# A change to a kernel

A Trainium2 kernel in raw Bass. Each change is traced through the code before it is run; then its result is given, and at the end why.

## The inputs

From the reference program:

~~~python
kernel_name = 'mk_prb_d1_jaxref_r4_d96c4e'
~~~

The reference program's inputs, by name, type and shape:

~~~text
L0_attn_x: float32 [8, 512, 256]
L0_attn_Wg: float32 [256, 256]
L0_attn_bg: float32 [256]
L0_attn_Wv: float32 [256, 256]
L0_attn_bv: float32 [256]
L0_attn_Wd: float32 [256, 256]
L0_attn_bd: float32 [256]
L0_ffn_Wg: float32 [8, 256]
L0_ffn_bg: float32 [8]
L0_ffn_bias: float32 [8]
L0_ffn_W1: float32 [8, 1024, 256]
L0_ffn_b1: float32 [8, 1024]
L0_ffn_W2: float32 [8, 256, 1024]
L0_ffn_b2: float32 [8, 256]
L0_ffn_Ws1: float32 [1024, 256]
L0_ffn_bs1: float32 [1024]
L0_ffn_Ws2: float32 [256, 1024]
L0_ffn_bs2: float32 [256]
~~~

## The kernel

This version passes the check below. Parts that the changes do not touch are left out, as marked.

~~~python
from contextlib import ExitStack, contextmanager
import concourse.bass as bass
from concourse import mybir
F32, F16, I32, U32 = mybir.dt.float32, mybir.dt.float16, mybir.dt.int32, mybir.dt.uint32
ALU, ACT, AX = mybir.AluOpType, mybir.ActivationFunctionType, mybir.AxisListType
RMAX, RADD = bass.bass_isa.ReduceOp.max, bass.bass_isa.ReduceOp.add
P = 128
SEQS, SEQ, D, H, E = 8, 512, 256, 1024, 8
TOKENS = SEQS * SEQ
# ... lines 10 to 17 stand in the diff
GATES = 3 * D
GCOL = GATES + E
XSCALE = 256.0
TOP = 2.0 ** 14
EXPONENT = 0x7F800000
EPS = 1e-5
SATURATED = 17.5
RING = 4
AHEAD = 3
PROJ = 6
EVENTS = PROJ + 2 * KH
EV_A, H_A, S_A = SEQS * EVENTS, SEQS * 2 * KH, 2 * SEQS
PER = 54
NPAR = 12
class Tally:
    def __init__(self, eng, sem):
        self.eng, self.sem, self.base, self.k = eng, sem, 0, 0
    def mark(self, ins):
        ins.then_inc(self.sem, 1)
        self.k += 1
    def settle(self):
        self.eng.wait_ge(self.sem, self.base + self.k)
    @contextmanager
    def loop(self, trips, per):
        start = self.k
        assert not self.base
        with self.eng.Fori(0, trips) as i:
            self.base, self.k = i * per + start, 0
            yield i
            assert self.k == per, self.k
        self.base, self.k = 0, start + trips * per
def layer(nc, x, w1, w2, gates, b1, b2, gbias, sbias, out):
    ctx = ExitStack()
    with ctx:
        def sb(name, shape, dt):
            return ctx.enter_context(nc.sbuf_tensor(name, shape, dt))
        def sem(name):
            return ctx.enter_context(nc.semaphore(name))
        xhl_dram = nc.dram_tensor("xhl_rows", (TOKENS + ROWS, 2 * D), F16, kind="Internal").ap()
# ... lines 57 to 69 stand in the diff
        before = sb("before", [P, P], F16)
        ones = sb("ones", [P, P], F16)
# ... lines 72 to 84 stand in the diff
        xt = [arena[:, 2048 + i * 1024:3072 + i * 1024] for i in range(2)]
        acc = arena[:, 4096:5120]
        sg = [arena[:, 5120 + i * 512:5632 + i * 512] for i in range(2)]
        tv = [arena[:, 6144 + i * 512:6656 + i * 512] for i in range(2)]
        dec = arena[:, 7168:7680]
# ... lines 90 to 96 stand in the diff
        at = last + 2 * KD * GCOL
        xhl = W[:, at:at + 4 * SEQ].rearrange("p (t n) -> p t n", t=TPB)
        xs = W[:, at + 4 * SEQ:at + 8 * SEQ].bitcast(F32)
        assert at + 8 * SEQ <= NW * WSET
        early = W[:, (NW - 2) * WSET:(NW - 1) * WSET].bitcast(F32)
        def landing(n, l):
            return early[:, l * HALF:(l + 1) * HALF] if isinstance(n, int) and n == 1 else stage[l][:, :]
        stats = small[:, 0:24].rearrange("p (t n) -> p t n", t=TPB)
        mv = small[:, 24:32].rearrange("p (t n) -> p t n", t=TPB)
        ve, rs, neghalf, half = small[:, 32:36], small[:, 36:40], small[:, 40:44], small[:, 44:46]
# ... lines 107 to 112 left out
        count = small[:, 124:132]
        count_i, pad_i = small[:, 132:140].bitcast(I32), small[:, 140:148].bitcast(I32)
        pad, pad_end, room = small[:, 148:156], small[:, 156:164], small[:, 164:172]
# ... lines 116 to 122 left out
        scratch_a, scratch_p = small[:, 228:229], small[:, 230:232]
        def table(a, b):
            return rt[:, a:b].rearrange("p (t e) -> p t e", e=E)
        z, eq, key, z2, pos, desc = (table(i * 32, i * 32 + 32) for i in range(6))
# ... lines 127 to 136 stand in the diff
        ps_t = bank[6]
        ps_t16 = ps_t[:, :].bitcast(F16)
        ps_l = bank[7]
        x_in = [sem(f"x_in{i}") for i in range(2)]
        w_in = [sem(f"w_in{i}") for i in range(2)]
        early_in = [sem(f"early_in{i}") for i in range(2)]
        gate_in, tab_in, bs2_in = sem("gate_in"), sem("tab_in"), sem("bs2_in")
        const_ok = sem("const_ok")
        spare_ok = sem("spare_ok")
        spare_out = sem("spare_out")
        stage_used = [sem(f"stage_used{i}") for i in range(2)]
        gw_ok = sem("gw_ok")
        ssq_ok, norm_ok, scale_ok, whi_ok = sem("ssq_ok"), sem("norm_ok"), sem("scale_ok"), sem("whi_ok")
        var_ok, rs_ok, xs_ok, xhi_ok, xhl_ok = (sem(n) for n in ("var_ok", "rs_ok", "xs_ok", "xhi_ok", "xhl_ok"))
        bias_ok = sem("bias_ok")
        b1_ok, iota_ok, bias_half = sem("b1_ok"), sem("iota_ok"), sem("bias_half")
        xhl_out = sem("xhl_out")
        xT_ps, xT_ok = sem("xT_ps"), sem("xT_ok")
        logit_ps, top_ok, tanh_ok, mask_ok, rank_ps = (
            sem(n) for n in ("logit_ps", "top_ok", "tanh_ok", "mask_ok", "rank_ps"))
        place_ok, entry_ok = sem("place_ok"), sem("entry_ok")
        list_out = [sem(f"list_out{i}") for i in range(2)]
        ev_ps, ev_act = sem("ev_ps"), sem("ev_act")
        hhl_ok, y_ps, y_ok = sem("hhl_ok"), sem("y_ps"), sem("y_ok")
# ... lines 161 to 170 stand in the diff
        block = ctx.enter_context(nc.Block())
        x_v = x.rearrange("(b t p) d -> b p t d", t=TPB, p=P)
        xhl_v = xhl_dram[0:TOKENS].rearrange("(b t p) d -> b p t d", t=TPB, p=P)
        out_v = out[0:TOKENS].rearrange("(b t p) d -> b p t d", t=TPB, p=P)
        w1_v = w1.rearrange("e (c p) h -> e p c h", p=P)
        w2_v = w2.rearrange("e (j p) d -> e p j d", p=P)
        def chunks(ap, n):
            return ap.rearrange("p (t n) -> p t n", t=n)
        @block.sync
        def _(sp):
            def load_x(b):
                sp.dma_start(chunks(xt[b % 2], TPB), x_v[b]).then_inc(x_in[b % 2], 16)
# ... lines 183 to 186 left out
            sp.dma_start(chunks(graw, KD), gates.rearrange("(c p) n -> p c n", p=P)).then_inc(gate_in, 16)
            load_w(0, 0)
            load_w(1, 0)
            sp.dma_start(PT[:, :, 4:NPAR], b1).then_inc(tab_in, 16)
            sp.dma_start(gb, gbias[0].partition_broadcast(P)).then_inc(tab_in, 16)
            sp.dma_start(gb2, gbias[1].partition_broadcast(P)).then_inc(tab_in, 16)
            sp.dma_start(sbt, sbias).then_inc(tab_in, 16)
            sp.dma_start(bs2[:, :], b2[0].partition_broadcast(P)).then_inc(bs2_in, 16)
# ... lines 195 to 197 left out
            sp.wait_ge(spare_ok, 2)
            list_v = list_dram.rearrange("(b r) c -> b (r c)", r=ROWS)
            sp.dma_start(list_v[0:P], spare).then_inc(spare_out, 16)
            sp.dma_start(list_v[P:LIST // ROWS], spare[0:LIST // ROWS - P]).then_inc(spare_out, 16)
            sp.dma_start(xhl_dram[TOKENS:].rearrange("(p t) d -> p (t d)", t=2),
                         zeros.bitcast(F16)).then_inc(spare_out, 16)
            sp.dma_start(out[TOKENS:].rearrange("(p t) d -> p (t d)", t=2), zeros).then_inc(spare_out, 16)
            def store_xhl(b):
                sp.wait_ge(xhl_ok, b + 1)
                sp.dma_start(xhl_v[b], xhl).then_inc(xhl_out, 16)
            def store_base(b):
                sp.wait_ge(y_ok, 2 * b + 2 + 2)
                sp.dma_start(out_v[b], chunks(acc, TPB)).then_inc(o_out, 16)
            def next_weights(n):
                for l in range(2):
                    sp.wait_ge(stage_used[l], n if n > 2 else 1)
                    load_w(l, n)
            store_xhl(0)
            for b in range(SEQS):
# ... lines 217 to 220 left out
                if b + 2 < SEQS:
                    sp.wait_ge(r_ok, 2 * b + 2)
                    load_x(b + 2)
                if b + 1 < SEQS:
                    store_xhl(b + 1)
                if b == SEQS - 1:
                    sp.wait_ge(route_ok, 1)
                    for u in range(2):
# ... lines 229 to 258 stand in the diff
            own = Tally(pool, pool_own)
            def made(ins):
                own.mark(ins)
            made(pool.memset(neghalf, -0.5))
            made(pool.memset(half, 0.5))
            made(pool.memset(ident[:, :], 0.0))
            made(pool.memset(identf[:, :], 0.0))
# ... lines 266 to 268 left out
            for m in (ident, identf):
                pool.affine_select(out=m[:, :], in_=m[:, :], compare_op=ALU.not_equal, fill=1.0, base=0,
                                   pattern=[[-1, P]], channel_multiplier=1).then_inc(const_ok, 1)
            pool.affine_select(out=before[:, :], in_=before[:, :], compare_op=ALU.is_ge, fill=1.0, base=0,
                               pattern=[[-1, P]], channel_multiplier=1).then_inc(const_ok, 1)
# ... lines 274 to 276 left out
            def norms(n):
# ... lines 278 to 282 left out
                pool.tensor_tensor(out=norm[:, 0:2], in0=total, in1=half, op=ALU.pow).then_inc(norm_ok, 1)
# ... lines 284 to 295 left out
            def add_bias(b):
                v = chunks(xt[b % 2], TPB)
                pool.tensor_tensor(out=v, in0=v, in1=bs2[:, :].unsqueeze(1).to_broadcast([P, TPB, D]),
                                   op=ALU.add).then_inc(bias_ok, 1)
# ... lines 300 to 306 left out
            def scatter(b):
# ... lines 308 to 310 left out
                for c in range(2 * TPB):
                    pool.indirect_dma_start(
                        list_dram, bass.IndirectOffsetOnAxis(ap=place[u][:, c:c + 1], axis=0),
                        entry[u][:, 2 * c:2 * c + 2], None).then_inc(list_out[u], 16)
            rstd(0)
            norms(0)
            made(pool.iota(spare.rearrange("p (r c) -> p r c", c=2)[:, :, 0], pattern=[[1, ROWS]], base=TOKENS,
                           channel_multiplier=0))
# ... lines 319 to 325 stand in the diff
            x_low(0)
            pool.wait_ge(b1_ok, 1)
            made(pool.partition_all_reduce(b1red, b1max, P, RMAX))
            own.settle()
# ... lines 330 to 333 left out
            for b in range(SEQS):
                if b + 2 < NW:
                    norms(b + 2)
                if b + 1 < SEQS:
                    rstd(b + 1)
                    x_low(b + 1)
                    add_bias(b + 1)
                    low_second(b + 1)
                scatter(b)
                if b + 1 < SEQS:
# ... lines 344 to 389 stand in the diff
            def squares(n, l, part):
                if part == 0:
                    if isinstance(n, int) and n < 2:
                        act.wait_ge((w_in, early_in)[n][l], 16)
# ... lines 394 to 398 left out
                ins = A(W[:, bass.ds(o, HALF // 2)], landing(n, l)[:, part * HALF // 2:(part + 1) * HALF // 2],
                        ACT.Square, accum_out=ssq[:, 2 * l + part:2 * l + part + 1])
                if (l, part) == (1, 1):
                    ins.then_inc(ssq_ok, 1)
            def high_part(n, l, part):
# ... lines 404 to 407 left out
                ins = A(W[:, bass.ds(o, HALF // 2)], landing(n, l)[:, part * HALF // 2:(part + 1) * HALF // 2],
                        ACT.Copy, scale=scl[:, l:l + 1])
                if part:
                    ins.then_inc(whi_ok, 1)
            def x_high(b):
                act.wait_ge(xs_ok, b + 1)
                A(xhl[:, :, 0:D], chunks(xs, TPB), ACT.Copy).then_inc(xhi_ok, 1)
            def x_T(b, u, i):
                act.wait_ge(xT_ps, b * 2 + i + 1)
                A(xT[u][:, 2 * i:2 * i + 2, :], chunks(ps_t16, 2), ACT.Copy).then_inc(xT_ok, 1)
            def score(b):
                act.wait_ge(top_ok, b + 1)
                A(top_t, small[:, 200:208], ACT.Tanh, scale=0.5).then_inc(tanh_ok, 1)
            def projection(b, u, i):
                ch, g = divmod(i, 3)
                act.wait_ge(ev_ps, b * EVENTS + i + 1)
# ... lines 424 to 427 left out
                A((sg[ch], tv[ch], dec)[g], ps_e[(2 * u + i) % RING][:, :], ACT.Tanh,
                  bias=sbt[:, 2 * g + ch:2 * g + ch + 1], scale=(a_half, a_gate, a_half)[g]).then_inc(ev_act, 1)
            def gelu(ev, m, i, k, p):
                act.wait_ge(ev_ps, ev + 1)
# ... lines 432 to 440 stand in the diff
                    if not last_:
                        if i in (2, 3):
                            high_part(b + 1, 0, i - 2)
                if last_:
                    act.wait_ge(xhl_out, 16 * SEQS)
                for i in range(2 * KH):
                    gelu(b * EVENTS + PROJ + i, b * 2 * KH + i, i, 2 * u + PROJ + i, PT[:, 0, :])
                    if not last_:
                        if i == 0:
                            act.wait_ge(xhl_out, b * 16 + 16)
# ... lines 451 to 454 left out
                            x_T(b + 1, 1 - u, (i - 8) // 2)
                        if 11 <= i < 15 and more_weights:
                            squares(b + 2, (i - 11) // 2, (i - 11) % 2)
                    elif i < 4:
# ... lines 459 to 466 stand in the diff
            act.nop().then_inc(ev_act, RING)
            act.wait_ge(gate_in, 16)
            for part in range(2):
                c = slice(part * GCOL, (part + 1) * GCOL)
                A(gw_flat[:, 0, c], graw[:, c], ACT.Square, accum_out=ssq[:, part:part + 1])
            A(ssq[:, 2:4], graw[:, 0:2], ACT.Square).then_inc(ssq_ok, 1)
            x_high(0)
            act.wait_ge(scale_ok, 1)
            A(gw_flat[:, 0, :], graw, ACT.Copy, scale=scl[:, 0:1]).then_inc(whi_ok, 1)
# ... lines 476 to 488 left out
            with act.Fori(0, SEQS // 2 - 2) as it:
                for v in range(2):
                    sequence(it * 2 + 1 + v, (1 + v) % 2)
            sequence(SEQS - 3, 1)
# ... lines 493 to 519 stand in the diff
            V = nc.vector
            def seq(ins):
                own.mark(ins)
                own.settle()
            def scales(n):
                dve.wait_ge(norm_ok, 1 if n is None else n + 2)
                seq(V.tensor_scalar(norm[:, 2:3], norm[:, 0:1], 16.0,
# ... lines 527 to 532 left out
                if n is None:
                    own.mark(V.tensor_scalar(a_gate, inv[:, 0:1], 1.0 / XSCALE, None, ALU.mult))
                    V.tensor_scalar(a_half, inv[:, 0:1], 0.5 / XSCALE, None, ALU.mult).then_inc(scale_ok, 1)
# ... lines 536 to 540 left out
                V.tensor_tensor(PT[:, bass.ds(n, 1), 2:3].squeeze(1), inv[:, 1:2], inv[:, 2:3],
                                ALU.mult).then_inc(scale_ok, 1)
            def low_part(n, l, part):
# ... lines 544 to 546 left out
                ins = V.scalar_tensor_tensor(out=W[:, bass.ds(o + HALF, HALF // 2)],
# ... lines 548 to 550 left out
                if part:
                    ins.then_inc(stage_used[l], 1)
            def variances(b, u):
# ... lines 554 to 561 left out
                V.tensor_scalar(ve.unsqueeze(2), mv[:, :, 1:2], EPS, XSCALE ** -2, ALU.add,
                                ALU.mult).then_inc(var_ok, 1)
            def normed(b, u):
                dve.wait_ge(rs_ok, b + 1)
                for t in range(TPB):
                    ins = V.tensor_scalar(xs[:, t * D:(t + 1) * D], xt[u][:, t * D:(t + 1) * D], mv[:, t, 0:1],
                                          rs[:, t:t + 1], ALU.subtract, ALU.mult)
                ins.then_inc(xs_ok, 1)
            def scan_input(b, ch):
                dve.wait_ge(ev_act, b * EVENTS + 3 * ch + 3 + RING)
# ... lines 572 to 574 left out
            def scan(ch):
                own.settle()
                V.tensor_tensor_scan(tv[ch], dec, sg[ch], 0.0, ALU.mult, ALU.add).then_inc(scan_ok, 1)
            def residual(b, u, i):
                dve.wait_ge(scanT_ps, b * 2 + i + 1 + 2)
                c = slice(i * 512, (i + 1) * 512)
                V.scalar_tensor_tensor(out=acc[:, c], in0=ps_t[:, :], scalar=0.5, in1=xt[u][:, c], op0=ALU.mult,
                                       op1=ALU.add).then_inc(r_ok, 1)
            def shared_result(b, i):
                dve.wait_ge(y_ps, (b * 2 + i + 1) * KH + RING)
                c = slice(i * 512, (i + 1) * 512)
                V.scalar_tensor_tensor(out=acc[:, c], in0=ps_y[i][:, :], scalar=PT[:, 0, 2:3], in1=acc[:, c],
                                       op0=ALU.mult, op1=ALU.add).then_inc(y_ok, 1)
            def best_two(b, part):
# ... lines 589 to 600 left out
                else:
# ... lines 602 to 607 left out
                    else:
                        V.tensor_tensor(mask.rearrange("p (t e) -> p t e", e=E), oh[:, 0], oh[:, 1],
                                        ALU.add).then_inc(top_ok, 1)
            def places(b, u):
# ... lines 612 to 621 left out
                V.tensor_scalar(v, top_t.unsqueeze(2), 0.5, 0.5, ALU.mult, ALU.add).then_inc(place_ok, 1)
            def split_h(ev, m, i, p):
                dve.wait_ge(ev_act, ev + 1 + RING)
                dve.wait_ge(y_ps, m + 1)
                hi, lo, v = hhl[i % RING][:, 0, :], hhl[i % RING][:, 1, :], h32[i % RING]
                seq(V.tensor_scalar(hi, v, p[:, 1:2], None, ALU.mult))
                V.scalar_tensor_tensor(out=lo, in0=v, scalar=p[:, 1:2], in1=hi, op0=ALU.mult,
                                       op1=ALU.subtract).then_inc(hhl_ok, 1)
            def sequence(b, u, first=False, last_=False):
# ... lines 631 to 643 left out
                for i in range(2 * KH):
# ... lines 645 to 653 left out
                    if i == 4 and not first:
                        dve.wait_ge(o_out, b * 16)
# ... lines 656 to 659 left out
                    if 11 <= i < 16 and not last_:
                        best_two(b + 1, i - 11)
                    if i == 3 and last_:
                        dve.wait_ge(stage_used[1], NW - 1)
                        scales(NW - 1)
# ... lines 665 to 695 stand in the diff
            V.engine_nop().then_inc(hhl_ok, RING)
            for e in range(E):
                own.mark(V.memset(desc[:, :, e], float(E - e)))
                own.mark(V.memset(ebase[:, e:e + 1], float(e * TOKENS)))
                own.mark(V.memset(carry[:, e:e + 1], float(e * TOKENS)))
            own.mark(V.memset(one, 1.0))
            own.mark(V.memset(scratch, 0.0))
# ... lines 703 to 709 left out
            V.scalar_tensor_tensor(out=gw_flat[:, 1, :], in0=graw, scalar=scl[:, 0:1], in1=gw_flat[:, 0, :],
                                   op0=ALU.mult, op1=ALU.subtract).then_inc(gw_ok, 1)
            dve.wait_ge(tab_in, 64)
            V.tensor_reduce(b1max, PT[:, :, 4:NPAR], AX.X, ALU.max, apply_absolute_value=True).then_inc(b1_ok, 1)
# ... lines 714 to 723 left out
                best_two(0, part)
            sequence(0, 0, first=True)
            with own.loop(SEQS // 2 - 1, 2 * PER) as it:
                for v in range(2):
# ... lines 728 to 755 stand in the diff
            PASSES = ((0, 0), (0, 1), (1, 0))
            def x_transposes(b, i):
                for q in range(2):
                    for t in range(TPB):
                        c = (2 * i + q) * P
                        ins = T.transpose(ps_t16[:, q * SEQ + t * P:q * SEQ + (t + 1) * P], xhl[:, t, c:c + P],
                                          ident[:, :])
                ins.then_inc(xT_ps, 1)
            def logits(b, u):
                pe.wait_ge(xT_ok, b * 2 + 2)
                for t in range(TPB):
                    for n in range(3 * KD):
                        c, (xp, wp) = n // 3, PASSES[n % 3]
                        ins = T.matmul(ps_l[:, t * E:(t + 1) * E], xT[u][:, 2 * xp + c, t * P:(t + 1) * P],
                                       gw[:, wp, c, GATES:GCOL], start=n == 0, stop=n == 3 * KD - 1)
                ins.then_inc(logit_ps, 1)
            def ranks(b):
                pe.wait_ge(top_ok, b + 1)
                for t in range(TPB + 1):
                    for v in range(min(t + 1, TPB)):
                        ins = T.matmul(ps_l[:, 64 + t * E:64 + (t + 1) * E], (before if v == t else ones)[:, :],
                                       mask[:, v * E:(v + 1) * E], start=v == 0, stop=v == min(t, TPB - 1))
                ins.then_inc(rank_ps, 1)
            def scan_transposes(b, i):
                for t in range(2 * i, 2 * i + 2):
                    for ch in range(KD):
                        o = (t % 2) * D + ch * P
                        ins = T.transpose(ps_t[:, o:o + P], tv[ch][:, t * P:(t + 1) * P], identf[:, :])
                ins.then_inc(scanT_ps, 1)
            def projection(b, u, i):
                ch, g = divmod(i, 3)
                pe.wait_ge(ev_act, b * EVENTS + i + 1)
                for n in range(3 * KD):
                    c, (xp, wp) = n // 3, PASSES[n % 3]
                    o = g * D + ch * P
                    ins = T.matmul(ps_e[(2 * u + i) % RING][:, :], gw[:, wp, c, o:o + P], xT[u][:, 2 * xp + c, :],
                                   start=n == 0, stop=n == 3 * KD - 1)
                ins.then_inc(ev_ps, 1)
            def weights(w, o, n):
                return W[:, o:o + n] if w is None else W[:, bass.ds(w + o, n)]
            def layer1(ev, k, j, rhs, w):
                pe.wait_ge(ev_act, ev + 1)
                for n in range(3 * KD):
                    c, (wp, xp) = n // 3, PASSES[n % 3]
# ... lines 800 to 805 stand in the diff
                if j == 0:
                    pe.wait_ge(y_ok, s + 1)
                for t in range(2):
                    for hp, wp in PASSES:
                        ins = T.matmul(ps_y[u][:, t * D:(t + 1) * D], hhl[i % RING][:, hp, t * P:(t + 1) * P],
                                       weights(w, (2 + wp) * HALF + j * D, D),
                                       start=(j, t, hp, wp) == (0, 0, 0, 0), stop=(j, hp, wp) == (KH - 1, 1, 0),
                                       skip_group_check=True)
                ins.then_inc(y_ps, 1)
            def make(b, u, k):
                if k < PROJ:
                    projection(b, u, k)
                else:
# ... lines 819 to 831 stand in the diff
                return pe.snap(s * WSET)
            def sequence(b, u, last_=False):
                for k in range(EVENTS):
                    if k + AHEAD < EVENTS:
                        make(b, u, k + AHEAD)
                    elif not last_:
                        make(b + 1, 1 - u, k + AHEAD - EVENTS)
                    i = k - PROJ
                    if i == 12 and last_:
# ... lines 841 to 852 stand in the diff
                        ranks(b)
                    if i == 3:
                        pe.wait_ge(scan_ok, b * 2 + 2)
                        pe.wait_ge(xT_ok, b * 2 + 2)
# ... lines 857 to 870 left out
            pe.nop().then_inc(y_ps, RING)
# ... lines 872 to 878 left out
            for k in range(AHEAD):
                make(0, 0, k)
            pe.wait_ge(stage_used[0], 1)
            pe.wait_ge(stage_used[1], 1)
            with pe.Fori(0, SEQS // 2 - 1) as it:
                for u in range(2):
# ... lines 885 to 909 stand in the diff
    from concourse.bass_utils import run_bass_kernel_spmd
    a = {k.replace("L0_", ""): np.asarray(v) for k, v in inputs.items()}
    b1 = np.concatenate([a["ffn_bs1"][None], a["ffn_b1"]])
    arrays = {
        "x": a["attn_x"].reshape(TOKENS, D),
# ... lines 915 to 929 left out
~~~

## The check

Each version is built for the chip and then run in the instruction-level simulator with its race detector on. The run must end, and the outputs must be finite and agree with the reference within bounds. A version can fail by a data race, a semaphore race, a deadlock, NaN or inf, wrong values, a read of memory that it has not written, or a refusal by the build. The simulator fills memory that was never written with NaN and refuses most reads of bytes that still belong to an earlier tile. The race detector takes semaphore waits and drains, with what follows from them, as order. Queue order serves between TensorE's matmuls and transposes, except in the row-tile case below; on another engine it does not order a compute instruction's write after an earlier compute instruction's read, whatever the distance. It also counts as data races, when nothing orders them, two engines on one PSUM bank and 32-partition quadrant, reads included; two matmuls from different row tiles of one tiling mode into one bank and quadrant; and two Pool instructions in which different Q7 cores both read or both write the same 16 partitions, the cores being counted from each operand's start partition. A wait on an engine's compute instruction covers its earlier compute instructions. Most reads of SBUF or PSUM bytes last written under another tensor's name are refused, padding included.

## Change 1, to the kernel above

~~~diff
--- before.py
+++ after.py
@@ -10,8 +10,12 @@
 TPB = SEQ // P
 KD, KH = D // P, H // P
 ROWS = 256
-SLOTS = 2 * TOKENS // ROWS + E - 1
-LIST = E * TOKENS + (E - 1) * ROWS
+SLOT = 128
+SLOTS = 2 * TOKENS // SLOT + E - 1
+LIST = E * TOKENS + -(-(E - 1) * SLOT // ROWS) * ROWS
+PAIRS = KH // 2
+DEEP = 4
+LISTS = 8
 NW = E + 1
 HALF = KD * H
 WSET = 4 * HALF
@@ -57,13 +61,13 @@
         list_dram = nc.dram_tensor("lists", (LIST, 2), U32, kind="Internal").ap()
         W = sb("W", [P, NW * WSET], F16)
         PT = sb("PT", [P, NW, NPAR], F32)
-        par = [sb(f"par{i}", [P, NPAR], F32) for i in range(2)]
+        par = [sb(f"par{i}", [P, NPAR], F32) for i in range(DEEP)]
         b2row = [sb(f"b2row{i}", [P, D], F32) for i in range(2)]
         stage = [sb(f"stage{i}", [P, HALF], F32) for i in range(2)]
         rows = [sb(f"rows{i}", [P, 4 * SEQ], F16) for i in range(2)]
         arena = sb("arena", [P, 7680], F32)
         small = sb("small", [P, 256], F32)
-        rt = sb("rt", [P, 480], F32)
+        rt = sb("rt", [P, 564], F32)
         bs2 = sb("bs2", [P, D], F32)
         ident = sb("ident", [P, P], F16)
         identf = sb("identf", [P, P], F32)
@@ -72,13 +76,13 @@
         token = sb("token", [P, SEQS * TPB], U32)
         entry = [sb(f"entry{i}", [P, 4 * TPB], U32) for i in range(2)]
         place = [sb(f"place{i}", [P, 2 * TPB], U32) for i in range(2)]
-        slot_list = [sb(f"slot_list{i}", [P, 2, 2], U32) for i in range(2)]
-        slot_add = [sb(f"slot_add{i}", [P, 2, 2], U32) for i in range(2)]
+        slot_list = [sb(f"slot_list{i}", [P, 2], U32) for i in range(LISTS)]
         slot_set = sb("slot_set", [P, SLOTS], I32)
         slot_at = sb("slot_at", [P, SLOTS], I32)
         xT = [r[:, :].rearrange("p (q n) -> p q n", q=4) for r in rows]
-        xg = [rows[0][:, i * 1024:(i + 1) * 1024].rearrange("p (t n) -> p t n", t=2) for i in range(2)]
-        xgT = [rows[1][:, i * 1024:(i + 1) * 1024].rearrange("p (q n) -> p q n", q=4) for i in range(2)]
+        xg = [rows[0][:, i * 512:(i + 1) * 512] for i in range(DEEP)]
+        xgT_flat = [rows[1][:, i * 512:(i + 1) * 512] for i in range(DEEP)]
+        xgT = [r.rearrange("p (q n) -> p q n", q=4) for r in xgT_flat]
         h32 = [arena[:, i * ROWS:(i + 1) * ROWS] for i in range(RING)]
         hhl = [arena[:, 1024 + i * ROWS:1024 + (i + 1) * ROWS].bitcast(F16).rearrange(
             "p (s n) -> p s n", s=2) for i in range(RING)]
@@ -90,7 +94,7 @@
         graw = arena[:, 4096:4096 + KD * GCOL]
         spare = arena[:, 6144:6656].bitcast(U32)
         zeros = arena[:, 6656:7168]
-        y_sb = [arena[:, 2048 + i * 512:2560 + i * 512] for i in range(2)]
+        y_sb = [arena[:, 2048 + i * D:2048 + (i + 1) * D] for i in range(2)]
         last = (NW - 1) * WSET
         gw_flat = W[:, last:last + 2 * KD * GCOL].rearrange("p (s n) -> p s n", s=2)
         gw = W[:, last:last + 2 * KD * GCOL].rearrange("p (s c n) -> p s c n", s=2, c=KD)
@@ -127,10 +131,9 @@
         oh = rt[:, 192:256].rearrange("p (k t e) -> p k t e", k=2, e=E)
         ohp = rt[:, 256:320].rearrange("p (k t e) -> p k t e", k=2, e=E)
         mask = rt[:, 320:336].bitcast(F16)
-        starts, starts_i = rt[:, 340:340 + SLOTS], rt[:, 380:380 + SLOTS].bitcast(I32)
-        sets = rt[:, 420:420 + SLOTS]
+        starts, starts_i = rt[:, 340:340 + SLOTS], rt[:, 412:412 + SLOTS].bitcast(I32)
+        sets = rt[:, 484:484 + SLOTS]
         ended = arena[:, 2048:2048 + SLOTS * E].rearrange("p (i e) -> p i e", e=E)
-        moved = arena[:, 2560:2560 + SLOTS * E].rearrange("p (i e) -> p i e", e=E)
         bank = [ctx.enter_context(nc.psum_tensor(f"bank{i}", [P, 512], F32)) for i in range(8)]
         ps_e = bank[0:4]
         ps_y = bank[4:6]
@@ -161,10 +164,10 @@
         scan_ok, scanT_ps, r_ok = sem("scan_ok"), sem("scanT_ps"), sem("r_ok")
         o_out = sem("o_out")
         route_ok = sem("route_ok")
-        list_in = [sem(f"list_in{i}") for i in range(2)]
+        list_in = [sem(f"list_in{i}") for i in range(LISTS)]
         b2_in = [sem(f"b2_in{i}") for i in range(2)]
-        rows_in = [sem(f"rows_in{i}") for i in range(2)]
-        add_ok, entries_ok = sem("add_ok"), sem("entries_ok")
+        rows_in = [sem(f"rows_in{i}") for i in range(DEEP)]
+        add_ok = sem("add_ok")
         rowsT_ps, rowsT_ok, par_ok = sem("rowsT_ps"), sem("rowsT_ok"), sem("par_ok")
         add_out = [sem(f"add_out{i}") for i in range(2)]
         dve_own, pool_own = sem("dve_own"), sem("pool_own")
@@ -229,30 +232,37 @@
                         sp.wait_ge(list_out[u], SEQS // 2 * 2 * TPB * 16)
                     sp.wait_ge(spare_out, 64)
                     def look_up(n):
-                        return (sp.value_load(slot_at[0:1, bass.ds(n, 1)], min_val=0, max_val=LIST - ROWS),
+                        return (sp.value_load(slot_at[0:1, bass.ds(n, 1)], min_val=0, max_val=LIST - SLOT),
                                 sp.value_load(slot_set[0:1, bass.ds(n, 1)], min_val=0, max_val=NW - 1))
-                    def entries(a, u):
-                        sp.dma_start(slot_list[u][:, :, :], list_dram[bass.ds(a, ROWS), :].rearrange(
-                            "(p t) c -> p t c", t=2)).then_inc(list_in[u], 16)
+                    def entries(a, v):
+                        sp.dma_start(slot_list[v][:, :], list_dram[bass.ds(a, SLOT), :]).then_inc(list_in[v], 16)
                     def second_bias(s, u):
                         sp.dma_start(b2row[u][:, :].unsqueeze(1),
                                      b2[bass.ds(s, 1), :].partition_broadcast(P)).then_inc(b2_in[u], 16)
-                    for u in range(2):
-                        a, s = look_up(u)
-                        entries(a, u)
-                        second_bias(s, u)
+                    for n in range(2):
+                        a, s = look_up(n)
+                        entries(a, n)
+                        second_bias(s, n)
+                    for n in range(2, LISTS):
+                        a, s = look_up(n)
+                        entries(a, n)
                     store_base(b)
-            def slot(n, u):
+            def biases(n, u):
                 a, s = look_up(n)
-                sp.wait_ge(rowsT_ps, n - 1)
-                sp.wait_ge(entries_ok, n - 1)
-                entries(a, u)
                 sp.wait_ge(y_ok, S_A + n - 1 + 2)
                 second_bias(s, u)
-            with sp.Fori(0, (SLOTS - 3) // 2) as it:
-                for u in range(2):
-                    slot(it * 2 + 2 + u, u)
-            slot(SLOTS - 1, 0)
+            def slot(n, v):
+                a, s = look_up(n)
+                sp.wait_ge(add_out[v % 2], (n - v) * 8 + 16 * (v // 2 + 1) - 16 * (LISTS // 2))
+                entries(a, v)
+                biases(n + 2 - LISTS, v % 2)
+            with sp.Fori(0, (SLOTS - LISTS) // LISTS) as it:
+                for v in range(LISTS):
+                    slot(it * LISTS + LISTS + v, v)
+            for n in range(SLOTS - (SLOTS - LISTS) % LISTS, SLOTS):
+                slot(n, n % LISTS)
+            for n in range(SLOTS + 2 - LISTS, SLOTS):
+                biases(n, n % 2)
             sp.wait_ge(o_out, 16 * SEQS)
         @block.gpsimd
         def _(pool):
@@ -319,7 +329,7 @@
             pool.memset(spare.rearrange("p (r c) -> p r c", c=2)[:, :, 1], 0).then_inc(spare_ok, 1)
             pool.memset(zeros, 0.0).then_inc(spare_ok, 1)
             made(pool.iota(token[:, :], pattern=[[P, SEQS * TPB]], base=0, channel_multiplier=1))
-            made(pool.iota(starts_i, pattern=[[ROWS, SLOTS]], base=0, channel_multiplier=0))
+            made(pool.iota(starts_i, pattern=[[SLOT, SLOTS]], base=0, channel_multiplier=0))
             own.settle()
             pool.nop().then_inc(iota_ok, 1)
             fill_entries(0)
@@ -344,46 +354,33 @@
                     fill_entries(b + 1)
                 if b + 1 == SEQS:
                     norms(NW)
-            def hold():
-                own.settle()
-                made(pool.tensor_tensor(out=scratch_p, in0=half, in1=half, op=ALU.mult))
-            def gather(n, u, wait=True):
-                if wait:
-                    pool.wait_ge(rowsT_ps, n - 1)
-                pool.wait_ge(list_in[u], (n - u) * 8 + 16)
-                if wait:
-                    hold()
-                for t in range(2):
-                    pool.indirect_dma_start(
-                        xg[u][:, t, :], None, xhl_dram,
-                        bass.IndirectOffsetOnAxis(ap=slot_list[u][:, t, 0:1], axis=0)).then_inc(rows_in[u], 16)
-            def scatter_add(n, u, wait=True):
+            def gather(n, v, first=False):
+                if not first:
+                    pool.wait_ge(rowsT_ps, n - DEEP + 1)
+                pool.wait_ge(list_in[v], (n - v) * 2 + 16)
+                pool.indirect_dma_start(
+                    xg[v % DEEP], None, xhl_dram,
+                    bass.IndirectOffsetOnAxis(ap=slot_list[v][:, 0:1], axis=0)).then_inc(rows_in[v % DEEP], 16)
+            def scatter_add(n, v, first=False):
+                u = v % 2
                 pool.wait_ge(add_ok, n + 1)
-                if wait:
-                    pool.wait_ge(add_out[1 - u], (n + u) * 16)
-                hold()
-                for t in range(2):
-                    pool.indirect_dma_start(
-                        out, bass.IndirectOffsetOnAxis(ap=slot_add[u][:, t, 0:1], axis=0),
-                        y_sb[u][:, t * D:(t + 1) * D], None, compute_op=ALU.add).then_inc(add_out[u], 16)
+                if not first:
+                    pool.wait_ge(add_out[1 - u], (n + u) * 8)
+                pool.indirect_dma_start(
+                    out, bass.IndirectOffsetOnAxis(ap=slot_list[v][:, 0:1], axis=0),
+                    y_sb[u], None, compute_op=ALU.add).then_inc(add_out[u], 16)
             pool.wait_ge(xhl_out, 16 * SEQS)
             pool.wait_ge(ev_ps, EVENTS * (SEQS - 1))
-            gather(0, 0, wait=False)
-            gather(1, 1, wait=False)
+            for n in range(DEEP):
+                gather(n, n, first=True)
+            for n in range(SLOTS):
+                if n + DEEP < SLOTS:
+                    gather(n + DEEP, (n + DEEP) % LISTS)
+                if n == 0:
+                    pool.wait_ge(o_out, 16 * SEQS)
+                scatter_add(n, n % LISTS, first=n == 0)
             for u in range(2):
-                gather(2 + u, u)
-                if u == 0:
-                    pool.wait_ge(o_out, 16 * SEQS)
-                scatter_add(u, u, wait=u > 0)
-            with own.loop((SLOTS - 5) // 2, 4) as it:
-                for u in range(2):
-                    gather(it * 2 + 4 + u, u)
-                    scatter_add(it * 2 + 2 + u, u)
-            gather(SLOTS - 1, 0)
-            for n in range(SLOTS - 3, SLOTS):
-                scatter_add(n, n % 2)
-            for u in range(2):
-                pool.wait_ge(add_out[u], 32 * ((SLOTS + 1 - u) // 2))
+                pool.wait_ge(add_out[u], 16 * ((SLOTS + 1 - u) // 2))
         @block.scalar
         def _(act):
             A = nc.scalar.activation
@@ -432,9 +429,17 @@
                 act.wait_ge(hhl_ok, m + 1)
                 A(h32[i % RING], ps_e[k % RING][:, 0:ROWS], ACT.Gelu, bias=p[:, 4 + i % KH:5 + i % KH],
                   scale=p[:, 0:1]).then_inc(ev_act, 1)
-            def rows_T(n, u):
+            def rows_T(n, v):
                 act.wait_ge(rowsT_ps, n + 1)
-                A(rows[1][:, u * 1024:(u + 1) * 1024], ps_t16, ACT.Copy).then_inc(rowsT_ok, 1)
+                A(xgT_flat[v % DEEP], ps_t16[:, 0:512], ACT.Copy).then_inc(rowsT_ok, 1)
+            def gelu_pair(ev, m, k, p):
+                act.wait_ge(ev_ps, ev + 1)
+                act.wait_ge(hhl_ok, m + 1)
+                for jj in range(2):
+                    c = slice(jj * SLOT, (jj + 1) * SLOT)
+                    ins = A(h32[k][:, c], ps_e[k][:, c], ACT.Gelu, bias=p[:, 4 + 2 * k + jj:5 + 2 * k + jj],
+                            scale=p[:, 0:1])
+                ins.then_inc(ev_act, 1)
             def sequence(b, u, last_=False):
                 for i in range(PROJ):
                     projection(b, u, i)
@@ -459,8 +464,8 @@
                         squares(NW - 1, i // 2, i % 2)
                     elif 5 <= i < 9:
                         high_part(NW - 1, (i - 5) // 2, (i - 5) % 2)
-                    if i == 13 and last_:
-                        rows_T(0, 0)
+                    if i in (13, 14) and last_:
+                        rows_T(i - 13, i - 13)
                 if not last_:
                     score(b + 1)
             nc.scalar.preload_act_table(ACT.Gelu)
@@ -493,27 +498,26 @@
             more_weights = False
             sequence(SEQS - 2, 0)
             sequence(SEQS - 1, 1, last_=True)
-            def weigh(n, u):
+            def weigh(n, v):
                 act.wait_ge(y_ok, S_A + n + 1 + 2)
-                for t in range(2):
-                    y = y_sb[u][:, t * D:(t + 1) * D]
-                    ins = A(y, y, ACT.Copy, scale=slot_add[u][:, t, 1:2].bitcast(F32))
-                ins.then_inc(add_ok, 1)
-            def slot(n, u, first=False, final=False):
+                y = y_sb[v % 2]
+                A(y, y, ACT.Copy, scale=slot_list[v][:, 1:2].bitcast(F32)).then_inc(add_ok, 1)
+            def slot(n, v, first=False, final=False):
                 act.wait_ge(par_ok, n + 1)
-                for j in range(KH):
-                    gelu(n * KH + EV_A + j, n * KH + H_A + j, j, j, par[u][:, :])
-                    if j == 2 and not first:
-                        weigh(n - 1, 1 - u)
-                    if j == 4 and not final:
-                        rows_T(n + 1, 1 - u)
-            slot(0, 0, first=True)
-            with act.Fori(0, (SLOTS - 3) // 2) as it:
-                for v in range(2):
-                    slot(it * 2 + 1 + v, (1 + v) % 2)
-            slot(SLOTS - 2, 1)
-            slot(SLOTS - 1, 0, final=True)
-            weigh(SLOTS - 1, 0)
+                for k in range(PAIRS):
+                    gelu_pair(n * PAIRS + EV_A + k, n * PAIRS + H_A + k, k, par[v % DEEP][:, :])
+                    if k == 1 and not first and not final:
+                        rows_T(n + 1, (v + 1) % LISTS)
+                    if k == 3 and not first:
+                        weigh(n - 1, (v - 1) % LISTS)
+            for n in range(LISTS):
+                slot(n, n, first=n == 0)
+            with act.Fori(0, (SLOTS - LISTS - 1) // LISTS) as it:
+                for v in range(LISTS):
+                    slot(it * LISTS + LISTS + v, v)
+            for n in range(SLOTS - 1 - (SLOTS - 1) % LISTS, SLOTS):
+                slot(n, n % LISTS, final=n == SLOTS - 1)
+            weigh(SLOTS - 1, (SLOTS - 1) % LISTS)
         @block.vector
         def _(dve):
             own = Tally(dve, dve_own)
@@ -665,31 +669,24 @@
                     if 8 <= i < 12 and last_:
                         low_part(NW - 1, (i - 8) // 2, (i - 8) % 2)
                     if i == 13 and last_:
-                        keep_entries(0, 0, first=True)
                         parameters(0, 0)
-            def keep_entries(n, u, first=False):
-                dve.wait_ge(list_in[u], (n - u) * 8 + 16)
-                if not first:
-                    dve.wait_ge(add_out[u], (n - u) * 16)
-                V.tensor_copy(slot_add[u][:, :, :].bitcast(I32),
-                              slot_list[u][:, :, :].bitcast(I32)).then_inc(entries_ok, 1)
             def parameters(n, u):
                 s = dve.value_load(slot_set[0:1, bass.ds(n, 1)], min_val=0, max_val=NW - 1)
                 V.tensor_copy(par[u][:, :], PT[:, bass.ds(s, 1), :].squeeze(1)).then_inc(par_ok, 1)
             def tables():
                 own.settle()
                 seq(V.tensor_tensor(count, carry, ebase, ALU.subtract))
-                seq(V.tensor_scalar(count_i, count, float(ROWS - 1), None, ALU.add))
-                seq(V.tensor_scalar(pad_i, count_i, -ROWS, None, ALU.bitwise_and))
+                seq(V.tensor_scalar(count_i, count, float(SLOT - 1), None, ALU.add))
+                seq(V.tensor_scalar(pad_i, count_i, -SLOT, None, ALU.bitwise_and))
                 seq(V.tensor_copy(pad, pad_i))
                 own.mark(V.tensor_scalar(room, pad, -1.0, float(TOKENS), ALU.mult, ALU.add))
                 seq(V.tensor_tensor_scan(pad_end, one, pad, 0.0, ALU.mult, ALU.add))
                 seq(V.tensor_tensor(ended, pad_end.unsqueeze(1).to_broadcast([P, SLOTS, E]),
                                     starts.unsqueeze(2).to_broadcast([P, SLOTS, E]), ALU.is_le))
-                own.mark(V.tensor_tensor(moved, ended, room.unsqueeze(1).to_broadcast([P, SLOTS, E]), ALU.mult))
                 seq(V.tensor_reduce(sets, ended, AX.X, ALU.add))
                 seq(V.tensor_scalar(slot_set[:, :], sets, float(E - 1), 1.0, ALU.min, ALU.add))
-                seq(V.tensor_reduce(sets, moved, AX.X, ALU.add))
+                seq(V.tensor_tensor(ended, ended, room.unsqueeze(1).to_broadcast([P, SLOTS, E]), ALU.mult))
+                seq(V.tensor_reduce(sets, ended, AX.X, ALU.add))
                 V.tensor_tensor(slot_at[:, :], sets, starts, ALU.add).then_inc(route_ok, 1)
                 dve.wait_ge(route_ok, 1)
             V.engine_nop().then_inc(y_ok, 2)
@@ -728,28 +725,31 @@
                     sequence(it * 2 + 1 + v, (1 + v) % 2)
             sequence(SEQS - 1, 1, last_=True)
             shared_result(SEQS - 1, 1)
-            def result(n, u):
-                dve.wait_ge(y_ps, (n + 1) * KH + H_A + RING)
+            def result(n, v):
+                u = v % 2
+                dve.wait_ge(y_ps, (n + 1) * PAIRS + H_A + RING)
                 dve.wait_ge(b2_in[u], (n - u) * 8 + 16)
-                V.scalar_tensor_tensor(out=chunks(y_sb[u], 2), in0=chunks(ps_y[u][:, :], 2), scalar=par[u][:, 2:3],
-                                       in1=b2row[u][:, :].unsqueeze(1).to_broadcast([P, 2, D]), op0=ALU.mult,
-                                       op1=ALU.add).then_inc(y_ok, 1)
-            def slot(n, u, first=False, final=False):
-                for j in range(KH):
-                    split_h(n * KH + EV_A + j, n * KH + H_A + j, j, par[u][:, :])
-                    if j == 0 and not first:
-                        result(n - 1, 1 - u)
-                    if j == 3 and not final:
-                        parameters(n + 1, 1 - u)
-                    if j == 7 and not final:
-                        keep_entries(n + 1, 1 - u, first)
-            slot(0, 0, first=True)
-            with own.loop((SLOTS - 3) // 2, 2 * KH) as it:
-                for v in range(2):
-                    slot(it * 2 + 1 + v, (1 + v) % 2)
-            slot(SLOTS - 2, 1)
-            slot(SLOTS - 1, 0, final=True)
-            result(SLOTS - 1, 0)
+                if isinstance(n, int) and n < 2:
+                    pass
+                else:
+                    dve.wait_ge(add_out[u], (n - u) * 8)
+                V.scalar_tensor_tensor(out=y_sb[u], in0=ps_y[u][:, 0:D], scalar=par[v][:, 2:3], in1=b2row[u][:, :],
+                                       op0=ALU.mult, op1=ALU.add).then_inc(y_ok, 1)
+            def slot(n, v, first=False, final=False):
+                for k in range(PAIRS):
+                    split_h(n * PAIRS + EV_A + k, n * PAIRS + H_A + k, k, par[v][:, :])
+                    if k == 0 and not final:
+                        parameters(n + 1, (v + 1) % DEEP)
+                    if k == 2 and not first:
+                        result(n - 1, (v - 1) % DEEP)
+            for n in range(DEEP - 1):
+                slot(n, n, first=n == 0)
+            with own.loop((SLOTS - DEEP) // DEEP, DEEP * PAIRS) as it:
+                for v in range(DEEP):
+                    slot(it * DEEP + DEEP - 1 + v, (DEEP - 1 + v) % DEEP)
+            for n in range(SLOTS - 1 - (SLOTS - DEEP) % DEEP, SLOTS):
+                slot(n, n % DEEP, final=n == SLOTS - 1)
+            result(SLOTS - 1, (SLOTS - 1) % DEEP)
         @block.tensor
         def _(pe):
             T = nc.tensor
@@ -800,6 +800,26 @@
                     ins = T.matmul(ps_e[k % RING][:, 0:ROWS], weights(w, wp * HALF + c * H + j * P, P),
                                    rhs[:, 2 * xp + c, :], start=n == 0, stop=n == 3 * KD - 1)
                 ins.then_inc(ev_ps, 1)
+            def pair1(ev, k, rhs, w):
+                pe.wait_ge(ev_act, ev + 1)
+                for jj in range(2):
+                    for n in range(3 * KD):
+                        c, (wp, xp) = n // 3, PASSES[n % 3]
+                        ins = T.matmul(ps_e[k][:, jj * SLOT:(jj + 1) * SLOT],
+                                       weights(w, wp * HALF + c * H + (2 * k + jj) * P, P), rhs[:, 2 * xp + c, :],
+                                       start=n == 0, stop=n == 3 * KD - 1)
+                ins.then_inc(ev_ps, 1)
+            def pair2(m, n, k, u, w):
+                pe.wait_ge(hhl_ok, m + 1 + RING)
+                if k == 0:
+                    pe.wait_ge(y_ok, n + S_A + 1)
+                for jj in range(2):
+                    for hp, wp in PASSES:
+                        ins = T.matmul(ps_y[u][:, 0:D], hhl[k][:, hp, jj * SLOT:(jj + 1) * SLOT],
+                                       weights(w, (2 + wp) * HALF + (2 * k + jj) * D, D),
+                                       start=(k, jj, hp, wp) == (0, 0, 0, 0),
+                                       stop=(k, jj, hp, wp) == (PAIRS - 1, 1, 1, 0))
+                ins.then_inc(y_ps, 1)
             def layer2(m, s, i, u, w):
                 pe.wait_ge(hhl_ok, m + 1 + RING)
                 j = i % KH
@@ -819,13 +839,12 @@
                     i = k - PROJ
                     s, j = divmod(i, KH)
                     layer1(b * EVENTS + k, 2 * u + k, j, xT[u][:, :, s * ROWS:(s + 1) * ROWS], None)
-            def row_transposes(n, u):
-                pe.wait_ge(rows_in[u], (n - u) * 16 + 32)
-                pe.wait_ge(rowsT_ok, n)
+            def row_transposes(n, v):
+                pe.wait_ge(rows_in[v % DEEP], (n - v % DEEP) * (16 // DEEP) + 16)
+                if not (isinstance(n, int) and n == 0):
+                    pe.wait_ge(rowsT_ok, n)
                 for q in range(4):
-                    for t in range(2):
-                        o = q * ROWS + t * P
-                        ins = T.transpose(ps_t16[:, o:o + P], xg[u][:, t, q * P:(q + 1) * P], ident[:, :])
+                    ins = T.transpose(ps_t16[:, q * P:(q + 1) * P], xg[v % DEEP][:, q * P:(q + 1) * P], ident[:, :])
                 ins.then_inc(rowsT_ps, 1)
             def weight_set(n):
                 s = pe.value_load(slot_set[0:1, bass.ds(n, 1)], min_val=0, max_val=NW - 1)
@@ -841,12 +860,14 @@
                         pe.wait_ge(route_ok, 1)
                         pe.wait_ge(r_ok, b * 2 + 2)
                         row_transposes(0, 0)
+                    if i == 13 and last_:
+                        row_transposes(1, 1)
                     if i >= 14 and last_:
                         if i == 14:
                             pe.wait_ge(stage_used[0], NW)
                             pe.wait_ge(stage_used[1], NW)
                             pe.wait_ge(rowsT_ok, 1)
-                        layer1(EV_A + i - 14, i - 14, i - 14, xgT[0], weight_set(0))
+                        pair1(EV_A + i - 14, i - 14, xgT[0], weight_set(0))
                     if i >= 0:
                         layer2(b * 2 * KH + i, b * 2 + i // KH, i, i // KH, None)
                     if k == 1:
@@ -885,25 +906,26 @@
                     sequence(it * 2 + u, u)
             sequence(SEQS - 2, 0)
             sequence(SEQS - 1, 1, last_=True)
-            def slot(n, u, w, final=False):
+            def slot(n, v, w, final=False, after=True):
                 w_next = None
-                for j in range(KH):
-                    if j + AHEAD < KH:
-                        layer1(n * KH + EV_A + j + AHEAD, j + AHEAD, j + AHEAD, xgT[u], w)
+                for k in range(PAIRS):
+                    if k + AHEAD < PAIRS:
+                        pair1(n * PAIRS + EV_A + k + AHEAD, k + AHEAD, xgT[v], w)
                     elif not final:
-                        i = j + AHEAD - KH
+                        i = k + AHEAD - PAIRS
                         if w_next is None:
                             pe.wait_ge(rowsT_ok, n + 2)
                             w_next = weight_set(n + 1)
-                        layer1(n * KH + EV_A + j + AHEAD, i, i, xgT[1 - u], w_next)
-                    layer2(n * KH + H_A + j, n + S_A, j, u, w)
-                    if j == 2 and not final:
-                        row_transposes(n + 1, 1 - u)
-            layer1(EV_A + 2, 2, 2, xgT[0], weight_set(0))
-            with pe.Fori(0, SLOTS // 2) as it:
-                for u in range(2):
-                    slot(it * 2 + u, u, weight_set(it * 2 + u))
-            slot(SLOTS - 1, 0, weight_set(SLOTS - 1), final=True)
+                        pair1(n * PAIRS + EV_A + k + AHEAD, i, xgT[(v + 1) % DEEP], w_next)
+                    pair2(n * PAIRS + H_A + k, n, k, v % 2, w)
+                    if k == 2 and after:
+                        row_transposes(n + 2, (v + 2) % DEEP)
+            pair1(EV_A + 2, 2, xgT[0], weight_set(0))
+            with pe.Fori(0, (SLOTS - 2) // DEEP) as it:
+                for v in range(DEEP):
+                    slot(it * DEEP + v, v, weight_set(it * DEEP + v))
+            for n in range((SLOTS - 2) // DEEP * DEEP, SLOTS):
+                slot(n, n % DEEP, weight_set(n), final=n == SLOTS - 1, after=n + 2 < SLOTS)
 def kernel(**inputs):
     import numpy as np
     import concourse.bacc as bacc
~~~

### Trace

1. The hunks in order.
- Constants: SLOT=128, SLOTS=2·4096/128+7=71, PAIRS=4, DEEP=4, LISTS=8; LIST=32768+ceil(896/256)·256=33792.
- `par` goes to 4 buffers, `rt` to 564 columns, `slot_list` to 8 of [P,2]; `slot_add` and `moved` go.
- `xg`, `xgT` become 4 buffers of 512 fp16 columns in rows[0], rows[1]; `y_sb` becomes 2 of 256.
- Semaphores: list_in ×8, rows_in ×4; entries_ok goes.
- SP: eight list loads ahead, then `slot` and `biases`.
- Pool: unrolled gather and scatter_add, `hold` gone.
- ACT: `rows_T`, `gelu_pair`, `weigh`, slot loop by 8.
- DVE: keep_entries gone, `tables`, `result`, `parameters`, slot loop by 4.
- PE: `pair1`, `pair2`, `row_transposes`, slot loop by 4.

2. Sizes. starts 340..411, starts_i 412..483 (71 ends at 483), sets 484..555, within 564. `ended` has 568 columns from arena 2048, to 2616; `moved` formerly began at 2560 and is gone. y_sb lies at 2048..2560. arena 2048..3072 is xt[0], whose last reader is residual of b=6; b=7 uses xt[1] at 3072. So `ended` overlaps nothing live. The list needs 33792·2 entries: list_v rows = 33792/256 = 132, `spare[0:4]` fills the rest. Max slot start: 7 sets fully... `max_val=LIST-SLOT`. Slots past the end: ended=8, sum of room plus start = 8·4096 − total pad + start; total pad ≤ 8192+8·127 rounded, at most 71 slots, so start − total ≤ 70·128−8192 = 768 and 32768+768+128 = 33664 fits 33792.

3. `tables` in place: `ended = ended*room` after `slot_set` seq settled; `sets` rewritten after the `slot_set` read settled. `room` is own.marked and then settled by later seqs. Each is followed by a settle. PER=54: tables is not in a loop, so the assert is untouched. `own.loop((71-4)//4=16, DEEP*PAIRS=16)`: per trip four slots × four split_h, each one seq, so 16 marks. The assert holds.

4. Trip counts. DVE: slots 0..2, loop 16·4 from 3 to 66, then range(71−1−67%4=67, 71): 67..70. In the loop v index is (3+v)%4 and n%4=(3+v)%4. ACT: 0..7, loop (62)//8=7 trips: 8..63; then 70−6=64..70. PE: Fori (69)//4=17: 0..67, then 68..70; after for n=68 only. SP: loop 63//8=7: n=8..63; then 71−7=64..70. biases cover n+2−8: 2..64, then 65..70. All contiguous.

5. Event counts. `gelu_pair(n*4+EV_A+k)` waits ev_ps. PE prior events: at the last sequence, pair1 k=0,1 at i=14,15, then k=2 afterwards, AHEAD=3. In slot n, k=0 issues pair 3, then k=1..3 issue 0..2 of n+1. ev_act at pair1: `ev+1`, initial RING=4 increments, so event e needs e−3 GELUs, bank k%4 freed by the event four before. For pair k=0, EV_A events: previous event in bank 0 by event EV_A−4, in sequence 7: EVENTS=22, PROJ+i with k=2u+PROJ+i; the u=1 gives bank (8+i)%4=i%4, i=12 in bank 0, matches EV_A−4. Good. h32 similarly: i%RING=0 for i=12, waits hhl_ok H_A−... `m+1` with RING initial. hhl[k] reuse is gated in split_h by `y_ps m+1` with 4 initial. Consistent.

6. layer2 to pair2 on y_ps: one per event either way. result waits (n+1)·4+H_A+4. At DVE k=2 of slot n, result(n−1) needs pair2 of n−1 all done: no cycle, since those need split_h of n−1, done. PE pair2(n,0) waits y_ok ≥ n+S_A+1; y_ok = 2 + 16 + results; for n: n+17 means n−1 results, i.e. results 0..n−2 done, so bank ps_y[n%2] is drained. For n=0, 17: shared_result(7,0) done, bank 4. Good: n=1 waits 18, shared_result(7,1), bank 5.

7. PSUM groups: pair1 fills ps_e[k] columns 0..127 then 128..255, each group closed before the next starts, with the jj=1 `start` clearing bits of the bank but not data. Fine. pair2: one group of 24 matmuls, start first and stop at (3,1,1,0); between its matmuls other banks are used. PASSES ends (1,0), so stop coincides with the last. M is SLOT=128 columns of hhl, output 128 partitions. Good.

8. hhl layout [P,2,256]: pair indices jj·128. The GELU writes h32[k] with two instructions, only the second incrementing; a wait covers earlier ones. split_h uses v=h32[i%4] 256 wide. p[:,4+2k+jj] for k=3,jj=1 is 11 <12. Good.

9. Row transposes into ps_t16: 512 fp16 columns. PE waits `rowsT_ok n`: ACT has emptied n−1. For n=0 the wait drops, but r_ok wait stands. For n=1 at i=13 it waits rowsT_ok 1, ACT rows_T(0) at i=13 of sequence 7, after gelu i=13, which needs ev_ps for event PROJ+13: PE makes it AHEAD earlier. Order in PE at k=19 (i=13): make of k+3=22 does nothing since last_. row_transposes(1,1) then layer2 of i=13. ACT at i=13 needs hhl_ok for m=7·16+13, i.e. split_h of i=9; needs no layer2 13. split_h of 9 needs y_ps of layer2 i=5ish. Fine. ACT's i=14 rows_T(1) needs rowsT_ps 2, from PE i=13, given rowsT_ok 1. Gelu 14 needs split_h 10 and so on. No cycle. rows_in[1]≥16: Pool gathers all four first, waiting list_in and ev_ps EVENTS·7; also not on DVE slots. Gather 0..3 require SP's lists, after route_ok at i before.

10. rows_in threshold: n=4,v=0: 4·4+16=32. Correct: each generation adds 16. Middle in PE loop row_transposes(n+2,(v+2)%4): n+2=6,v=2: (4)·4+16=32. Correct. list_in: n=8,v=0: 8·2+16=32. Correct.

11. xg reuse: gather(n) writes xg[n%4], waits rowsT_ps n−3, i.e. transposes 0..n−4 done. Right. xgT reuse: ACT rows_T(n) writes xgT[n%4], last read by pair1 of n−4. ACT's rowsT_ps n+1 wait comes from row_transposes(n) on PE, issued in slot n−2 after all pair1 of n−4. Ordered. xg overlaps rows[0]=xT[0], xgT overlaps rows[1]=xT[1], still used by sequence 7 (u=1)! rows_T(0) writes rows[1] 0..511 at ACT i=13 of the last sequence. xT[1] reads: layer1 for b=7 through event k=21, issued by PE at k=18 (i=12), before row_transposes(0) if that printed call sits at i==12: make(k+AHEAD) runs at the top of the trip, k=18 makes 21. The transposes follow, and ACT waits on them. Good. rows[0]: gathers wait ev_ps EVENTS·7=154, all events of sequence 6 done. Good; now it covers four buffers of xT[0] and that wait covers them all.

12. Slot list. gather reads column 0, weigh reads column 1 as scale, scatter_add column 0. Overwrite by SP at n=8: `add_out[v%2]`, (n−v)·8+16(v//2+1)−64: n=8,v=0: 64+16−64=16: scatter 0 done. n=9,v=1: add_out[1]≥16, slot 1. n=10: 64+32−64=32: slots 0,2. Good. Scatter follows weigh and gather. ACT weigh's read of slot_list needs SP's landing: via y_ok from DVE result, from PE rows_in, from Pool's list_in. Transitive chain: list_in → gather → rows_in → PE transpose → ... → y_ok. Ordered.

13. Is the add_out wait exact? At the time SP waits ≥16 on add_out[0], could scatter 2 have contributed? scatter 2 waits add_out[1]≥(2+0)·8=16; scatter 1 waits add_out[0]≥(1+1)·8=16. So serial: n=3 (u=1): add_out[0]≥32. Scatter 2 begins after scatter 1 finished, which began after scatter 0. Sound.

14. y_sb reuse: result(n) waits add_out[u]≥(n−u)·8: n=2:16. Good. In the Fori n is symbolic from 3; result(n−1)=2 at least, where `isinstance` is false so it waits. At slot 3's v=0: result(2, (3−1)%4=2), u=0: n=2 → 16. weigh(n) writes y in place after y_ok. add_ok n+1 then.

15. Deadlock test in the steady state. DVE slot n k=2 result(n−1) waits add_out for n−3: needs weigh(n−3), done by ACT in slot n−2 after k=3. ACT slot n−2 k=3 needs DVE split_h of slot n−3 k=3, done. Fine. Pool unrolled: at step n, gather(n+4) comes before scatter_add(n); gather(n+4) waits rowsT_ps n+1 → transposes 0..n, PE slot n−2 k=2; and list_in for n+4. SP's list n+4 waits scatter n−4: done. But SP does biases between: for list N, preceding biases(N−1+2−8=N−7) waits y_ok S_A+N−7−1+2 = N−8+18: results through N−9. With N=n+4, results through n−5: done. No cycle. rowsT_ps n+1 does not need scatter n. Good.

16. b2row reuse: biases(n) waits results to n−2 (count n−1). Right. par reuse: parameters(n+1) at slot n k=0 writes par[(n+1)%4], last used by slot n−3: DVE result(n−3) issued at slot n−2, and ACT GELU reads of n−3 (ACT done, since DVE split_h(n−3) waited ev_act). DVE's own read of par[...][2:3] by result(n−3), then writing in slot n: queue order does not serve; a settle covers it, since own.settle in split_h of slots n−1 onwards waits for a later marked op, which covers earlier ones. DVE before ACT: par_ok n+1.
par RAW on DVE: parameters(n+1) unmarked at slot n k=0, read by split_h(n+1) after the settles of k=1..3, whose marked op is later; covered. par(0) is written at i==13, then later split_h's follow before slot 0.

17. PE weight_set snap and ACT h32 order: DVE split_h's `lo` unmarked reads h32[k]; ACT's rewrite waits hhl_ok. Good.

18. Removed `hold`: it made Pool settle before an indirect DMA. What did it guard? Offsets are read by the DMA from slot_list, ordered by list_in waits. In scatter_add(n), slot_list was waited for by gather's list_in on the same Pool queue, and add_ok waits. The source y_sb: add_ok. After `norms(NW)` no Pool compute touches these bytes. Nothing else printed waits on those marks; own sits after its last settle.

19. Is Pool order of xg WAR by PE fine? Yes by rowsT_ps. Race on DRAM `out`: scatter 0 waits o_out 128 and has spare_out through SP: zeros store to out[TOKENS:] was completed by spare_out≥64 on SP before lists, reaching Pool via list_in. Padded slots scatter to tokens TOKENS..+255: spare iota per row base TOKENS+r, r up to 255; a slot of 128 at offset 128·k has distinct entries in itself? A list segment aligned to 128 gives either 0..127 or 128..255 of the spare; distinct. Room for padding within one list region: list e starts e·4096, aligned. Trailing slots also 128-aligned.

20. xhl_dram row indices up to 4351, present. Weight of spare: column 1 zero. Memory: slot_list as scale: `[P,1]` view bitcast of U32, fp32, legal. Entry DMA [P,2] from list rows of 128: p → row a+p; matched with partition p of xg. Output y partition = token p. Good.

21. y_sb and `ended` overlap: y_sb[0] 2048..2303 and y_sb[1] 2304..2559 are written by result on DVE after `tables` settled; same-engine, route_ok waited. shared acc at 4096 is apart. xt[1] is at 3072. Old y_sb spanned to 3072, so it shrinks.

22. par_ok count: parameters(0) gives 1, then one per slot. ACT waits n+1. ACT rows_T(n+1) in slot n k=1: n=0 is first and skipped, as rows_T(1) was done at i=14. n=1: rows_T(2), PE row_transposes(2) in slot 0 k=2. PE slot 0 k=1 waits rowsT_ok 2: done. PE slot 1 k=1 waits rowsT_ok 3: ACT slot 1 k=1 after GELU pair 1 of slot 1, available from PE slot 0 k=2. GELU needs hhl_ok of DVE slot 0 k=1 and par_ok 2. Fine. PE slot n k=2: row_transposes(n+2) waits rowsT_ok n+2: met. The final slot 70 skips rows_T(71); slot 69 does rows_T(70). 

23. ps_t in bank 6: last residual read by DVE r_ok, waited. ps_t16 transposes on PE and ACT read are alternated. PE ps_e bank and ACT reads: ev_act. Two GELUs versus pair1: exclusive.

24. SP's last waits are o_out only; Pool waits add_out[u]: 16·36 for u=0, 16·35 for u=1: counts 36 and 35. Correct.
SP Fori: the symbolic threshold `(n - v) * 8 + ...` for v=0: n−v=8·(it+1), ×8=64(it+1), +16−64: fine. In the unrolled tail n=64: v=0: 512+16−64=464=29·16: slots 0..56 even, 29. Right. biases u parity: n+2−8 parity v. `look_up(n)` is called twice per n, with value_load registers; whether registers suffice the printed lines do not show.

25. SP deadlock: SP slot n=8 waits add_out[0]≥16, and store_base(7) precedes. o_out is needed by Pool before scatter 0; SP issues store_base before slot 8. biases(2) precedes result(2): SP slot 8 waits scatter 0, which needs weigh(0) at ACT slot 1 k=3, needing DVE result(0) at DVE slot 1 k=2. b2row 0 and 1 preloaded. Result(2) at DVE slot 3 k=2 waits b2_in[0]≥2·8+16=32 from biases(2), after scatter 0. Result(3) needs biases(3), after scatter 1 (weigh(1), ACT slot 2 k=3). Result(n) needs scatter n−2, same as y_sb. No cycle.

26. Weighing. Counts, banks and buffer lives agree in every phase. The riskiest new access is scatter_add reading `slot_list` directly while SP refills it; `sp.wait_ge(add_out[v % 2], ...)` closes it at 16 for n=8. The remaining doubt is instruction or register capacity in the unrolled Pool loop and left-out lines. The forecast is that the version passes.

Verdict before the run: it passes the check (chance of passing: 77 in 100).

### Result

The version passed the check. It also gave the right result on a Trainium2 chip.

## Why change 1 passed

A near version failed with a data race:

~~~text
RaceCondition: Single-core race (core 0)
WRITE(par0) without proper synchronization with prior op READ(par0) which is DVE instruction #785, but this WRITE is only synchronized with DVE instructions through #783.
Prior Instruction I-4901 : DVE TensorScalarPtr wait:S[b2_in0]>=16 out=[dt.float32@arena_set+2048:[[7680, 128], [1, 256]]] in=[dt.float32@bank4_set:[[512, 128], [1, 256]], dt.float32@par0_set+2:[[12, 128], [1, 1]], dt.float32@b2row0_set:[[256, 128], [1, 256]]] op0=AluOpType.mult reverse0=False op1=AluOpType.add reverse1=False apply_transpose=False is_tensor_scalar_addr=False is_scalar_tensor_tensor=True is_tensor_tensor_scan=False negate_second_output=False  update:S[y_ok]++1
[cut]
~~~

From that version to this one (the hunks that bear on the fault; 2 others are left out):

~~~diff
--- before.py
+++ after.py
@@ -62,5 +62,5 @@
         W = sb("W", [P, NW * WSET], F16)
         PT = sb("PT", [P, NW, NPAR], F32)
-        par = [sb(f"par{i}", [P, NPAR], F32) for i in range(2)]
+        par = [sb(f"par{i}", [P, NPAR], F32) for i in range(DEEP)]
         b2row = [sb(f"b2row{i}", [P, D], F32) for i in range(2)]
         stage = [sb(f"stage{i}", [P, HALF], F32) for i in range(2)]
@@ -513,5 +506,5 @@
                 act.wait_ge(par_ok, n + 1)
                 for k in range(PAIRS):
-                    gelu_pair(n * PAIRS + EV_A + k, n * PAIRS + H_A + k, k, par[v % 2][:, :])
+                    gelu_pair(n * PAIRS + EV_A + k, n * PAIRS + H_A + k, k, par[v % DEEP][:, :])
                     if k == 1 and not first and not final:
                         rows_T(n + 1, (v + 1) % LISTS)
@@ -733,5 +726,6 @@
             sequence(SEQS - 1, 1, last_=True)
             shared_result(SEQS - 1, 1)
-            def result(n, u):
+            def result(n, v):
+                u = v % 2
                 dve.wait_ge(y_ps, (n + 1) * PAIRS + H_A + RING)
                 dve.wait_ge(b2_in[u], (n - u) * 8 + 16)
@@ -740,24 +734,21 @@
                 else:
                     dve.wait_ge(add_out[u], (n - u) * 8)
-                V.scalar_tensor_tensor(out=y_sb[u], in0=ps_y[u][:, 0:D], scalar=par[u][:, 2:3], in1=b2row[u][:, :],
+                V.scalar_tensor_tensor(out=y_sb[u], in0=ps_y[u][:, 0:D], scalar=par[v][:, 2:3], in1=b2row[u][:, :],
                                        op0=ALU.mult, op1=ALU.add).then_inc(y_ok, 1)
-            def slot(n, u, first=False, final=False):
+            def slot(n, v, first=False, final=False):
                 for k in range(PAIRS):
-                    split_h(n * PAIRS + EV_A + k, n * PAIRS + H_A + k, k, par[u][:, :])
-                    if k == 0 and first:
-                        parameters(n + 1, 1 - u)
+                    split_h(n * PAIRS + EV_A + k, n * PAIRS + H_A + k, k, par[v][:, :])
+                    if k == 0 and not final:
+                        parameters(n + 1, (v + 1) % DEEP)
                     if k == 2 and not first:
-                        result(n - 1, 1 - u)
-                        if not final:
-                            parameters(n + 1, 1 - u)
-            slot(0, 0, first=True)
-            slot(1, 1)
-            slot(2, 0)
-            with own.loop((SLOTS - 5) // 2, 2 * PAIRS) as it:
-                for v in range(2):
-                    slot(it * 2 + 3 + v, (1 + v) % 2)
-            slot(SLOTS - 2, 1)
-            slot(SLOTS - 1, 0, final=True)
-            result(SLOTS - 1, 0)
+                        result(n - 1, (v - 1) % DEEP)
+            for n in range(DEEP - 1):
+                slot(n, n, first=n == 0)
+            with own.loop((SLOTS - DEEP) // DEEP, DEEP * PAIRS) as it:
+                for v in range(DEEP):
+                    slot(it * DEEP + DEEP - 1 + v, (DEEP - 1 + v) % DEEP)
+            for n in range(SLOTS - 1 - (SLOTS - DEEP) % DEEP, SLOTS):
+                slot(n, n % DEEP, final=n == SLOTS - 1)
+            result(SLOTS - 1, (SLOTS - 1) % DEEP)
         @block.tensor
         def _(pe):
~~~

The easiest place to break was reuse of `par` on DVE. `result` reads `par[v][:, 2:3]` in an instruction that increments only `y_ok`, so no DVE wait covers it until the next `own.settle()`; the `ev_act` and `y_ps` waits at the head of `split_h` do not.

The near version had two buffers and issued `result(n - 1, 1 - u)` followed at once by `parameters(n + 1, 1 - u)`, which overwrites the same buffer. The message shows this pair: #785 waits `S[b2_in0]>=16` and reads bank4, par0+2 and b2row0, so it is `result(0)`. The write to par0, synchronised only through #783, is `parameters(2, 0)`, the only write to par0 between `result(0)` and the next settle; #783 is likely the `hi` instruction of the k == 2 `split_h`, the last one settled.

This version has `range(DEEP)` buffers and `parameters(n + 1, (v + 1) % DEEP)` at k == 0. The buffer's last DVE reader is `result(n - 3)`, issued in slot n - 2 at k == 2. The k == 3 `split_h` there marks a later instruction and settles, which covers it before slot n writes. `gelu_pair` uses `par[v % DEEP]` to match.

The deciding rule is the check's: on DVE, queue order does not order a write after an earlier read, and a wait on an engine's compute instruction covers its earlier compute instructions.

The trace in hindsight. The forecast was right. Step 16 decided it: it named `result(n−3)` as the last DVE reader of the buffer that `parameters(n+1)` writes, said "queue order does not serve", and closed it with the settle in `split_h`. The first such settle already comes in slot n - 2 at k == 3, which only strengthens that close. 

Step 26 named the `slot_list` refill as the riskiest access; the near run failed on `par`, which step 16 had closed. The result settles the doubts about register capacity in step 24 and about unrolled code size and left-out lines in step 26.

To carry over. When a DVE per-partition parameter buffer is recycled and its last reader only raises another engine's semaphore, find the DVE wait between that read and the next overwrite. More buffers help only if a wait or an explicit drain that covers the read, here a settle on a later instruction, falls in the gap.
